# A change to a kernel

A Trainium2 kernel in raw Bass. Each change is traced through the code before it is run; then its result is given, and at the end why.

## The inputs

From the reference program:

~~~python
kernel_name = 'mk_conv_seq_d1_conv_nchw256_r4_849ad8'
_drawn_inputs = setup_inputs
def setup_inputs(seed: int=0):
    np.random.seed(seed)
    _w = jnp.asarray
    def _rec_inputs():
        import jax
        import jax.numpy as jnp
        _gk = jax.random.key(seed)
        x = -0.0003957 + 1 * jax.random.normal(jax.random.fold_in(_gk, 1), (16, 64, 56, 56), jnp.float32)
        return x
    x = _rec_inputs()
    def _L0_conv_setup():
        import jax, jax.numpy as jnp
        import numpy as np
        EPS = 1e-05
        CG_GROUPS = 4
        CG_ALPHA = 2.0
        def conv3x3(x, w, stride=1):
            return jax.lax.conv_general_dilated(x, w, window_strides=(stride, stride), padding=((1, 1), (1, 1)), dimension_numbers=('NCHW', 'OIHW', 'NCHW'))
        def qconv_cg(x, w, theta):
            cin = x.shape[1]
            base = cin // CG_GROUPS
            yp = conv3x3(x[:, :base], w[:, :base])
            yr = conv3x3(x[:, base:], w[:, base:])
            d = jax.nn.sigmoid(CG_ALPHA * (yp - theta[None, :, None, None]))
            return yp + d * yr
        def bn(x, gamma, beta, mean, var):
            inv = gamma * jax.lax.rsqrt(var + EPS)
            return x * inv[None, :, None, None] + (beta - mean * inv)[None, :, None, None]
        key = jax.random.key(seed)
        k0, k1, k2 = jax.random.split(key, 3)
        C = 64
        x = jax.random.normal(k0, (16, C, 56, 56), jnp.float32)
        scale = 1.0 / np.sqrt(C * 9)
        w_a = jax.random.normal(k1, (C, C, 3, 3), jnp.float32) * scale
        w_b = jax.random.normal(k2, (C, C, 3, 3), jnp.float32) * scale
        z = jnp.zeros((C,), jnp.float32)
        o = jnp.ones((C,), jnp.float32)
        return dict(x=x, w_a=w_a, theta_a=z, gamma_a=o, beta_a=z, mean_a=z, var_a=o, w_b=w_b, theta_b=z, gamma_b=o, beta_b=z, mean_b=z, var_b=o)
    _L0_conv_all = _L0_conv_setup()
    _L0_conv_in = {k: v for k, v in _L0_conv_all.items() if k in ('w_a', 'theta_a', 'gamma_a', 'beta_a', 'mean_a', 'var_a', 'w_b', 'theta_b', 'gamma_b', 'beta_b', 'mean_b', 'var_b')}
    del _L0_conv_all
    return {'x': x, 'L0_conv_w_a': _L0_conv_in['w_a'], 'L0_conv_theta_a': _L0_conv_in['theta_a'], 'L0_conv_gamma_a': _L0_conv_in['gamma_a'], 'L0_conv_beta_a': _L0_conv_in['beta_a'], 'L0_conv_mean_a': _L0_conv_in['mean_a'], 'L0_conv_var_a': _L0_conv_in['var_a'], 'L0_conv_w_b': _L0_conv_in['w_b'], 'L0_conv_theta_b': _L0_conv_in['theta_b'], 'L0_conv_gamma_b': _L0_conv_in['gamma_b'], 'L0_conv_beta_b': _L0_conv_in['beta_b'], 'L0_conv_mean_b': _L0_conv_in['mean_b'], 'L0_conv_var_b': _L0_conv_in['var_b']}
def setup_inputs(seed=0):
    import zlib
    import numpy as np
    out = dict(_drawn_inputs(seed))
    spreads = {'L0_conv_theta_a': (0.0, 0.428),
     'L0_conv_gamma_a': (1.0, 0.2),
     'L0_conv_beta_a': (0.0, 0.1),
     'L0_conv_mean_a': (0.0, 0.1),
     'L0_conv_var_a': (1.0, 0.2),
     'L0_conv_theta_b': (0.0, 0.352),
     'L0_conv_gamma_b': (1.0, 0.2),
     'L0_conv_beta_b': (0.0, 0.1),
     'L0_conv_mean_b': (0.0, 0.1),
     'L0_conv_var_b': (1.0, 0.2)}
    factors = {}
    for name, (base, spread) in spreads.items():
        noise = np.random.default_rng([zlib.crc32(name.encode()), seed]).standard_normal(out[name].shape)
        drawn = base * np.exp(spread * noise) if base else spread * noise
        out[name] = jnp.asarray(drawn.astype(out[name].dtype))
    for name, factor in factors.items():
        out[name] = (out[name] * factor).astype(out[name].dtype)
    return out
~~~

## The kernel

This version passes the check below. Parts that the changes do not touch are left out, as marked.

~~~python
from contextlib import ExitStack
import concourse.bass as bass
from concourse import mybir
ALU = mybir.AluOpType
ACT = mybir.ActivationFunctionType
F32 = mybir.dt.float32
F32R = mybir.dt.float32r
P = 128
EPS = 1e-5
ALPHA = 2.0
GROUPS = 4
TAPS = 3
BANK = 512
GR = 16
ROWS = 2 * GR
BLK, BLK_B = 8, 9
SHORT, SHORT_PAIRS = 7, 2
YR_BANKS, YP_BANKS = 5, 3
TURNS = ((0, 1, 2, 3), (0, 3, 2, 1), (1, 0, 3, 2), (2, 1, 0, 3))
ROUND = len(TURNS)
OFFSET = (20, 0, 6, 12)
EARLY = 3
WARM = 10
W_BANK, W_STEPS = 4, (40, 50)
XH_IMGS, X_IMGS, H_IMGS, MIX, OUT_RING = 4, 6, 4, 4, 4
MARGIN = 8
AHEAD, SOON = 8, 4
def gated_conv_pair_kernel(nc, x, w_a, theta_a, gamma_a, beta_a, mean_a, var_a,
                           w_b, theta_b, gamma_b, beta_b, mean_b, var_b, out):
    B, C, H, W = x.shape
    assert C == GROUPS * GR and GROUPS * ROWS == P and B % 2 == 0
    SLOTS = H // 2
    XS = SLOTS + 1
    PITCH = W + 1
    HALF = BLK // 2
    HRING = H_IMGS * SLOTS
    EDGE = BLK
    assert BLK_B * PITCH - 1 <= BANK and SLOTS == 3 * BLK + HALF == 3 * BLK_B + 1 and B % EDGE == 0
    a_slots = []
    for pair in range(B // 2):
        size = SHORT if pair < SHORT_PAIRS else BLK
        for img in (2 * pair, 2 * pair + 1):
# ... lines 43 to 46 left out
    NA = len(a_slots)
    a_of = {(img, t): n for n, parts in enumerate(a_slots) for img, first, k in parts
            for t in range(first, first + k)}
    NB, NE = 3 * B, B // EDGE
    second = []
    for img in range(B):
# ... lines 53 to 55 left out
    second[-4:] = [second[-3], second[-2], second[-4], second[-1], ("e", 1)]
    def b_slots(n):
        return n // 3, 1 + n % 3 * BLK_B, BLK_B
    def a_needed(blk):
        kind, n = blk
        if kind == "e":
            return a_of[(n + 1) * EDGE - 1, SLOTS - 1] + 1
        img, s0, k = b_slots(n)
        return max(a_of[img, t] for t in range(s0 - 1, s0 + k)) + 1
    order, place = [], {}
# ... lines 66 to 68 left out
        ready = nb < len(second) and na >= a_needed(second[nb]) and place["a", a_needed(second[nb]) - 1] + MARGIN <= n
        blk = second[nb] if na == NA or ready and order[-1][0] == "a" else ("a", na)
        place[blk] = n
        order.append(blk)
    TOTAL = len(order)
    assert TOTAL % ROUND == 0
    def turn(g, b):
        return TURNS[g].index(b % ROUND)
    def visited(g, visit):
        return visit // ROUND * ROUND + TURNS[g][visit % ROUND]
    def visits(g, b):
        return b // ROUND * ROUND + turn(g, b) + 1
    def bank_groups(b):
        return sorted(range(1, GROUPS), key=lambda g: turn(g, b) * 18 + OFFSET[g])
    def group_before(g, b):
        if g == 0 or g == bank_groups(b)[0]:
            return None
        return bank_groups(b)[bank_groups(b).index(g) - 1]
    def slots_of(blk):
        kind, n = blk
        return BLK_B if kind == "b" else EDGE if kind == "e" else sum(k for img, t, k in a_slots[n])
    def leading(blk):
        return 1 - slots_of(blk) % 2
    second_of = {blk: n for n, blk in enumerate(second)}
    def residual_done(img):
        return second_of["b", 3 * img + 2] + 1
    edge_sources = [n for n, parts in enumerate(a_slots) if parts[0][1] == 0 or parts[0][1] + parts[0][2] == SLOTS]
    chunks = []
    for parts in a_slots:
        img, t, k = parts[0]
        last = XS if t + k + HALF >= SLOTS else t + k + 1
        chunks.append((img, t + 1 if t else 0, last) if len(parts) == 1 else None)
    def chunks_needed(n):
        return sum(c is not None for c in chunks[:n + 1])
    with ExitStack() as ctx:
        def sb(name, shape, dt=F32):
            return ctx.enter_context(nc.sbuf_tensor(name, shape, dt))
        def sem(name):
            return ctx.enter_context(nc.semaphore(name))
        x32 = sb("x32", [P, X_IMGS * XS, W])
        x_hi = sb("x_hi", [P, XH_IMGS, 1 + XS * PITCH + 1], F32R)
        x_lo = sb("x_lo", [P, XH_IMGS, 1 + XS * PITCH + 1], F32R)
        h_hi = sb("h_hi", [P, 1 + HRING * PITCH + 1], F32R)
        h_lo = sb("h_lo", [P, 1 + HRING * PITCH + 1], F32R)
        mix = sb("mix", [P, MIX, BLK_B * W])
        rows_out = sb("rows_out", [P, OUT_RING, BLK_B * W])
        EDGE_COLS = 1 + EDGE * PITCH + 1
        NAT, PAD = C * TAPS * TAPS, (TAPS + 1) * TAPS * C * 2
        early = sb("early", [P, 2 * (NAT + PAD)])
# ... lines 118 to 122 left out
        e_lo = sb("e_lo", [P, 2, EDGE_COLS], F32R)
        x_edge = early[:, 0:EDGE * W]
# ... lines 125 to 138 left out
        inv = sb("inv", [P, 2])
        mi = sb("mi", [P, 2])
        shift = sb("shift", [P, 2])
        gate_bias = sb("gate_bias", [P, 2])
        psum_flat = ctx.enter_context(nc.psum_tensor("acc", [P, 8 * BANK], F32))
# ... lines 144 to 162 left out
        hpads_zero = sem("hpads_zero")
        x_first = [sem(f"x_first{n}") for n in range(2)]
        x_landed = [sem(f"x_landed{n}") for n in range(X_IMGS)]
        xhi_ready = sem("xhi_ready")
        xlo_ready = sem("xlo_ready")
        visit_done = [sem(f"visit_done{g}") for g in range(GROUPS)]
        gate_ready = sem("gate_ready")
        gated_ready = sem("gated_ready")
        mixed_ready = sem("mixed_ready")
        h_ready = sem("h_ready")
        hhi_ready = sem("hhi_ready")
        hlo_ready = sem("hlo_ready")
        resid_ready = sem("resid_ready")
        out_ready = sem("out_ready")
        out_stored = [sem(f"out_stored{n}") for n in range(OUT_RING)]
        wedge_zero = sem("wedge_zero")
# ... lines 179 to 181 left out
        x_edge_landed = [sem(f"x_edge_landed{n}") for n in range(NE)]
        def slots(tile, t, k):
            return tile[:, 1 + t * PITCH:1 + (t + k) * PITCH].rearrange("p (s w) -> p s w", w=PITCH)
        def rows_of(bank, blk):
            first, k = bank * BANK, slots_of(blk)
            if leading(blk):
                at = psum_flat[:, first:first + k * PITCH]
            elif bank:
                at = psum_flat[:, first - 1:first - 1 + k * PITCH]
            else:
                return psum_flat[:, 0:k * PITCH].rearrange("p (s w) -> p s w", w=PITCH)[:, :, :W]
            return at.rearrange("p (s w) -> p s w", w=PITCH)[:, :, 1:]
        def yr_rows(b):
            return rows_of(b % YR_BANKS, order[b])
        def yp_rows(b):
            return rows_of(YR_BANKS + b % YP_BANKS, order[b])
        def mixed(b):
            return mix[:, b % MIX, 0:slots_of(order[b]) * W]
        def mix_rows(b):
            return mixed(b).rearrange("p (s w) -> p s w", w=W)
        def in_middle(tile, n):
            parts = a_slots[n]
            img, s, k = parts[0]
            t = (img % H_IMGS) * SLOTS + s
            if len(parts) == 1:
                return slots(tile, t, k)[:, :, 1:1 + W]
            pair = slots(tile, (img % H_IMGS) * SLOTS, 2 * SLOTS).rearrange("p (i s) w -> p i s w", i=2)
            return pair[:, :, s:s + k, 1:1 + W]
        def as_block(tile, n):
            if len(a_slots[n]) == 1:
                return tile.rearrange("p (s w) -> p s w", w=W)
            return tile.rearrange("p (i s w) -> p i s w", i=2, w=W)
        def x_chunk(n):
            img, s0, s1 = chunks[n]
            t = (img % X_IMGS) * XS
            return x32[:, t + s0:t + s1, :]
        def split_chunk(tile, n):
            img, s0, s1 = chunks[n]
            return slots(tile[:, img % XH_IMGS], s0, s1 - s0)[:, :, 1:1 + W]
        def edges_kept(eng, n):
            img, t, k = a_slots[n][0]
            img += len(a_slots[n]) - 1
            if n in edge_sources and img >= H_IMGS:
                kept = a_of[img - H_IMGS, t if t == 0 else SLOTS - 1]
                eng.wait_ge(edges_ready, 2 * (edge_sources.index(kept) + 1))
        block = ctx.enter_context(nc.Block())
        x_rows = x.rearrange("b c (s q) w -> b q c s w", q=2)
        out_rows = out.rearrange("b c (s q) w -> b q c s w", q=2)
        def rows_at(tile, slot0, dram, img, q, s0, s1):
            if q == 0:
                lo, hi, back = max(s0, 1), s1, 1
            else:
                lo, hi, back = s0, min(s1, SLOTS), 0
            return tile[q:P:2, slot0 + lo:slot0 + hi, :], dram[img, 1 - q, :, lo - back:hi - back, :]
        def load_x(eng, img, s0, s1, done, parities=(0, 1)):
            for q in parities:
                to, src = rows_at(x32, (img % X_IMGS) * XS, x_rows, img, q, s0, s1)
                eng.dma_start(to, src).then_inc(done, 16)
        @block.sync
        def _(sp):
            def stored(m):
                return out_stored[m % OUT_RING]
            def store(m):
                kind, n = second[m]
                sp.wait_ge(out_ready, m + 1)
                if kind == "e":
                    for q, row in ((0, H - 1), (1, 0)):
                        sp.dma_start(out[n * EDGE:(n + 1) * EDGE, :, row].rearrange("b c w -> c b w"),
                                     rows_out[q:P:2, m % OUT_RING, 0:EDGE * W].rearrange("p (b w) -> p b w", w=W)
                                     ).then_inc(stored(m), 16)
                    return
                img, s0, k = b_slots(n)
                for q in range(2):
                    sp.dma_start(out_rows[img, 1 - q, :, s0 - 1 + q:s0 - 1 + q + k],
                                 rows_out[q:P:2, m % OUT_RING].rearrange("p (s w) -> p s w", w=W)
                                 ).then_inc(stored(m), 16)
            def load_x_edge(n):
                for q, row in ((0, H - 1), (1, 0)):
                    sp.dma_start(x_edge[q:P:2].rearrange("p (b w) -> p b w", w=W),
                                 x[n * EDGE:(n + 1) * EDGE, :, row].rearrange("b c w -> c b w")
                                 ).then_inc(x_edge_landed[n], 16)
            sp.dma_start(w_nat[0].rearrange("o i a b -> o (i a b)"),
                         w_a.rearrange("o i a b -> o (i a b)")).then_inc(w_landed[0], 16)
            sp.wait_ge(xpads_zero, 1)
            load_x(sp, 0, 0, SHORT + 1, x_first[0], (0,))
            load_x(sp, 0, SHORT + 1, XS, x_landed[0])
            sp.wait_ge(xpads_zero, 2)
            load_x(sp, 1, 0, SHORT + 1, x_first[1])
            sp.dma_start(w_nat[1].rearrange("o i a b -> o (i a b)"),
                         w_b.rearrange("o i a b -> o (i a b)")).then_inc(w_landed[1], 16)
            load_x(sp, 1, SHORT + 1, XS, x_landed[1])
            for img in range(2, X_IMGS):
                load_x(sp, img, 0, XS, x_landed[img])
            sp.wait_ge(wt_ready, 4)
            load_x_edge(0)
            for m, (kind, n) in enumerate(second):
                if kind == "b" and n % 3 == 0 and 0 < n and n // 3 - 1 + X_IMGS < B:
                    img = n // 3 - 1
                    sp.wait_ge(resid_ready, residual_done(img))
                    load_x(sp, img + X_IMGS, 0, XS, x_landed[img % X_IMGS])
                if kind == "b" and n == 3 * EDGE + 6:
                    sp.wait_ge(resid_ready, second_of["e", 0] + 1)
                    load_x_edge(1)
                store(m)
            for n in range(OUT_RING):
                sp.wait_ge(out_stored[n], 32 * len(range(n, len(second), OUT_RING)))
        @block.gpsimd
        def _(pool):
            nc.gpsimd.memset(h_lo[:, 0:BANK].bitcast(F32), 0.0).then_inc(zeros_ready, 1)
            nc.gpsimd.memset(ident[:], 0.0).then_inc(ident_ready, 1)
            pool.wait_ge(ident_ready, 1)
            nc.gpsimd.affine_select(out=ident[:], in_=ident[:], compare_op=ALU.not_equal, fill=1.0,
                                    base=0, pattern=[[-1, C]], channel_multiplier=1
                                    ).then_inc(ident_ready, 1)
            rows = [theta_a, gamma_a, beta_a, mean_a, var_a, theta_b, gamma_b, beta_b, mean_b, var_b]
            for n, v in enumerate(rows):
                pool.dma_start(prm_rows[n:n + 1, :], v.rearrange("(a c) -> a c", a=1)
                               ).then_inc(prm_landed, 16)
            for n, t in enumerate((h_hi, h_lo)):
                if t is h_lo:
                    pool.wait_ge(zeros_ready, 1)
                    pool.wait_ge(warm_done, 1)
                nc.gpsimd.memset(t[:, 0:1].bitcast(F32), 0.0)
                nc.gpsimd.memset(t[:, 1::PITCH].bitcast(F32), 0.0).then_inc(hpads_zero, 2)
            for n, t in enumerate((w_edge_hi, w_edge_lo)):
                nc.gpsimd.memset(t[:].bitcast(F32), 0.0).then_inc(wedge_zero, 1)
                pool.wait_ge(wedge_zero, n + 1)
                pool.wait_ge((whi_ready, wlo_ready)[n], 4)
                for c in range(2):
                    nc.gpsimd.tensor_copy(t[:, c * TAPS:(c + 1) * TAPS, c:P:2],
                                          (w_hi[1], w_lo[1])[n][:, c * TAPS:(c + 1) * TAPS, c:P:2]
                                          ).then_inc(wedge_ready, 1)
            for t in (e_hi, e_lo):
                nc.gpsimd.memset(t[:].bitcast(F32), 0.0).then_inc(ecols_zero, 1)
            pool.wait_ge(ecols_zero, 2)
            for n in edge_sources:
                img, s, k = a_slots[n][0]
                if img == EDGE and s == 0:
                    for g in range(GROUPS):
                        pool.wait_ge(visit_done[g], visits(g, place["e", 0]))
                pair = len(a_slots[n])
                for tile, h, ready in ((e_hi, h_hi, hhi_ready), (e_lo, h_lo, hlo_ready)):
                    pool.wait_ge(ready, n + 1)
                    at, to = (SLOTS - 1, tile[:, 0]) if s else (0, tile[:, 1])
                    src = slots(h, (img % H_IMGS) * SLOTS, pair * SLOTS).rearrange("p (i s) w -> p i s w", i=pair)
                    nc.gpsimd.tensor_copy(slots(to, img % EDGE, pair), src[:, :, at]).then_inc(edges_ready, 1)
        @block.tensor
        def _(pe):
            def weights(k, c, bank):
                pe.wait_ge(wpad_ready, 4 * k + 3 + c)
                pe.wait_ge(wpad_odd_ready, 2 * k + 1 + c)
                for dx in range(TAPS):
                    to = psum[:, bank, dx * P:(dx + 1) * P].rearrange("p (c q) -> p q c", q=2)
                    for mq in range(2):
                        last = pe.transpose(
                            to[:, mq], w_pad[k][:, 2 * c - mq + 1, dx].rearrange("o i q -> o (i q)"),
                            ident[:])
                last.then_inc(wt_ready, 1)
# ... lines 340 to 364 left out
            def sums(bank, blk):
                kind, n = blk
                to = psum[:, bank, 0:slots_of(blk) * PITCH - 1 + leading(blk)]
                if kind == "a" and len(a_slots[n]) == 2:
                    return to.rearrange("p (i w) -> p i w", i=2)
                return to
            UNITS = 2 * TAPS * 3
            SPARE = SHORT * PITCH - 1
            def unit(g, b, u):
                kind, n = blk = order[b]
                hi, lo = {"a": (w_hi[0], w_lo[0]), "b": (w_hi[1], w_lo[1]), "e": (w_edge_hi, w_edge_lo)}[kind]
                kind3, tap = divmod(u, 2 * TAPS)
                part, w = ((0, hi), (0, lo), (1, hi))[kind3]
                c, dx = divmod(tap, TAPS)
                bank = YR_BANKS + b % YP_BANKS if g == 0 else b % YR_BANKS
                alone = g == 0
                return pe.matmul(sums(bank, blk), w[g * ROWS:(g + 1) * ROWS, tap],
                                 moving(blk, part, c, dx, g),
                                 start=(u == 0 and (alone or g == bank_groups(b)[0])),
                                 stop=(u == UNITS - 1 and (alone or g == bank_groups(b)[-1])))
            def begins(g, visit):
                return UNITS * visit + (0 if g == 0 and visit < EARLY else OFFSET[g])
            steps = {}
            for g in (1, 2, 3, 0):
                for visit in range(TOTAL):
                    for u in range(UNITS):
                        steps.setdefault(begins(g, visit) + u, []).append((g, visit, u))
            for step in sorted(steps):
# ... lines 393 to 403 left out
                for g in (2, 3):
                    if step < OFFSET[g]:
                        if step == 0:
                            pe.wait_ge(xhi_ready, 1)
                            pe.wait_ge(whi_ready, 1)
                        pe.matmul(psum[:, g - 1, 0:SPARE], w_hi[0][g * ROWS:(g + 1) * ROWS, 0],
                                  x_hi[g * ROWS:(g + 1) * ROWS, 0, 1:1 + SPARE], start=True, stop=True)
                for g, visit, u in steps[step]:
                    b = visited(g, visit)
                    kind, n = blk = order[b]
                    if u == 0 and g == bank_groups(b)[0]:
                        if kind == "a":
                            pe.wait_ge(xhi_ready, chunks_needed(n))
                            if n == 0:
                                pe.wait_ge(whi_ready, 1)
                        else:
                            pe.wait_ge(hhi_ready, a_needed((kind, n)))
                            if (kind, n) == ("b", 0):
                                pe.wait_ge(hpads_zero, 4)
                            if kind == "e":
                                pe.wait_ge(edges_ready, 2 * (edge_sources.index(a_needed(blk) - 1) + 1))
                                pe.wait_ge(wedge_ready, 4)
                        if b >= YR_BANKS:
                            pe.wait_ge(gated_ready, b - YR_BANKS + 1)
                    if b == 0 and g == 1 and u == TAPS:
                        pe.wait_ge(whi_ready, 2)
                    if b == 0 and g == 1 and u == 2 * TAPS:
                        pe.wait_ge(wlo_ready, 2)
                    if u == 4 * TAPS and g == bank_groups(b)[0]:
                        if kind == "a":
                            pe.wait_ge(xlo_ready, chunks_needed(n))
                        else:
                            pe.wait_ge(hlo_ready, a_needed((kind, n)))
                    if u == 0 and group_before(g, b):
                        pe.wait_ge(visit_done[group_before(g, b)], visits(group_before(g, b), b))
                    if g == 0 and u == 0 and b >= YP_BANKS:
                        pe.wait_ge(mixed_ready, b - YP_BANKS + 1)
                    if g == 0 and u == 0 and b == 1:
                        pe.wait_ge(wlo_ready, 2)
                    if g == 0 and u == 0 and b == 2:
# ... lines 444 to 448 left out
                    if u == UNITS - 1:
                        mm.then_inc(visit_done[g], 1)
        @block.scalar
        def _(act):
            def weights_hi(k, c, bank):
                act.wait_ge(wt_ready, 2 * k + c + 1)
                nc.scalar.activation(w_hi[k][:, c * TAPS:(c + 1) * TAPS].rearrange("p t m -> p (t m)"),
                                     psum[:, bank, 0:TAPS * P], ACT.Copy).then_inc(whi_ready, 1)
            def weights_odd(k):
                act.wait_ge(w_landed[k], 16)
                for lo, hi in ((0, 2), (2, 3)):
                    nc.scalar.activation(w_pad[k][:, lo:hi, :, :, 1],
                                         w_nat[k][:, :, lo:hi].rearrange("o i a b -> o a b i"),
                                         ACT.Copy).then_inc(wpad_odd_ready, 1)
            def split_hi(n):
                if chunks[n] is None:
                    return
                img, s0, s1 = chunks[n]
                if img < 2 and s0 == 0:
                    act.wait_ge(x_first[img], 32)
                elif s0 == (SHORT + 1 if img < 2 else 0):
                    act.wait_ge(x_landed[img % X_IMGS], 32 * (img // X_IMGS + 1))
                nc.scalar.activation(split_chunk(x_hi, n), x_chunk(n), ACT.Copy).then_inc(xhi_ready, 1)
            act.wait_ge(xpads_zero, 1)
            load_x(nc.scalar, 0, 0, SHORT + 1, x_first[0], (1,))
            weights_odd(0)
            act.wait_ge(xcols_zero, 1)
            split_hi(0)
            for c in range(2):
                weights_hi(0, c, 6 + c)
            for n in range(1, SOON):
                split_hi(n)
            weights_odd(1)
            act.wait_ge(rvar_ready, 2)
            nc.scalar.activation(rstd0[:], rvar[:], ACT.Sqrt).then_inc(rstd0_ready, 1)
            for n in range(SOON, AHEAD - 2):
                split_hi(n)
            for c in range(2):
                weights_hi(1, c, W_BANK)
                split_hi(AHEAD - 2 + c)
            act.wait_ge(consts_ready, 1)
            def gate(b):
                kind, n = order[b]
                k = 0 if kind == "a" else 1
                act.wait_ge(visit_done[0], visits(0, b))
                if b >= MIX:
                    was, m = order[b - MIX]
                    if was == "a":
                        act.wait_ge(hlo_ready, m + 1)
                    else:
                        act.wait_ge(resid_ready, second_of[was, m] + 1)
                nc.scalar.activation(mix_rows(b), yp_rows(b), ACT.Sigmoid, scale=ALPHA,
                                     bias=gate_bias[:, k:k + 1]).then_inc(gate_ready, 1)
            def finish(b):
                kind, n = order[b]
                if kind == "a":
                    act.wait_ge(mixed_ready, b + 1)
                    nc.scalar.activation(mixed(b), mixed(b), ACT.Relu, scale=inv[:, 0:1],
                                         bias=shift[:, 0:1]).then_inc(h_ready, 1)
                    if n == 0:
                        act.wait_ge(hpads_zero, 4)
                    act.wait_ge(h_ready, n + 1)
                    edges_kept(act, n)
                    nc.scalar.activation(in_middle(h_hi, n), as_block(mixed(b), n), ACT.Copy
                                         ).then_inc(hhi_ready, 1)
                    return
                m = second_of[kind, n]
                act.wait_ge(resid_ready, m + 1)
                rows = rows_out[:, m % OUT_RING, 0:slots_of(order[b]) * W]
                nc.scalar.activation(rows, rows, ACT.Relu, bias=shift[:, 1:2]).then_inc(out_ready, 1)
            def split_ahead(b):
                kind, n = order[b]
                if kind == "a" and n + AHEAD < NA:
                    split_hi(n + AHEAD)
            for first in range(0, TOTAL, ROUND):
                for b in range(first, first + 3):
                    gate(b)
                for b in range(first, first + 2):
                    finish(b)
                gate(first + 3)
                for b in range(first + 2, first + 4):
                    finish(b)
                for b in range(first, first + 4):
                    split_ahead(b)
        @block.vector
        def _(dve):
            def zero_x_pads(lo, hi):
                pads = x32[:, lo * XS:hi * XS].rearrange("p (i s) w -> p i s w", s=XS)
                nc.vector.memset(pads[:, :, 0:XS:XS - 1, :], 0.0).then_inc(xpads_zero, 1)
            zero_x_pads(0, 1)
            zero_x_pads(1, X_IMGS)
# ... lines 540 to 543 left out
            def weights_even(k):
                for q in range(2):
                    nc.vector.memset(w_pad[k][:, TAPS * q, :, :, q], 0.0).then_inc(wpad_ready, 1)
                dve.wait_ge(w_landed[k], 16)
                for lo, hi in ((0, 1), (1, 3)):
                    nc.vector.tensor_copy(w_pad[k][:, lo + 1:hi + 1, :, :, 0],
                                          w_nat[k][:, :, lo:hi].rearrange("o i a b -> o a b i")
                                          ).then_inc(wpad_ready, 1)
            weights_even(0)
            def weights_lo(k, c, bank):
                dve.wait_ge(whi_ready, 2 * k + c + 1)
                part = w_hi[k][:, c * TAPS:(c + 1) * TAPS].rearrange("p t m -> p (t m)")
                nc.vector.tensor_tensor(w_lo[k][:, c * TAPS:(c + 1) * TAPS].rearrange("p t m -> p (t m)"),
                                        psum[:, bank, 0:TAPS * P], part.bitcast(F32),
                                        ALU.subtract).then_inc(wlo_ready, 1)
            chain = [0]
            def link(ins):
                chain[0] += 1
                ins.then_inc(prm_chain, 1)
                dve.wait_ge(prm_chain, chain[0])
            def batch_norms():
                dve.wait_ge(prmT_ready, 1)
                nc.vector.tensor_copy(prm[:].rearrange("p k n -> p (k n)"), psum[:, 7, 0:10]
                                      ).then_inc(rvar_ready, 1)
                dve.wait_ge(rvar_ready, 1)
                theta, gamma, beta, mean, var = (prm[:, :, n] for n in range(5))
                link(nc.vector.tensor_scalar(veps[:], var, EPS, None, ALU.add))
                nc.vector.reciprocal(rvar[:], veps[:]).then_inc(rvar_ready, 1)
                dve.wait_ge(rstd0_ready, 1)
                link(nc.vector.tensor_tensor(sq[:], rstd0[:], rstd0[:], ALU.mult))
                link(nc.vector.tensor_tensor(corr[:], sq[:], veps[:], ALU.mult))
# ... lines 575 to 581 left out
            def split_lo(n):
                if chunks[n] is None:
                    return
                dve.wait_ge(xhi_ready, chunks_needed(n))
                nc.vector.tensor_tensor(split_chunk(x_lo, n), x_chunk(n), split_chunk(x_hi, n).bitcast(F32),
                                        ALU.subtract).then_inc(xlo_ready, 1)
            for c in range(2):
                weights_lo(0, c, 6 + c)
            split_lo(0)
            split_lo(1)
            dve.wait_ge(prm_landed, 160)
            for q in range(2):
                nc.vector.tensor_copy(prm_dup[:, :, q], prm_rows[:]).then_inc(prmdup_ready, 1)
            for n in range(2, SOON):
                split_lo(n)
# ... lines 597 to 603 left out
            def gated(b):
                dve.wait_ge(gate_ready, b + 1)
                last = bank_groups(b)[-1]
                dve.wait_ge(visit_done[last], visits(last, b))
                nc.vector.tensor_tensor(mix_rows(b), mix_rows(b), yr_rows(b), ALU.mult).then_inc(gated_ready, 1)
            def summed(b):
                dve.wait_ge(gated_ready, b + 1)
                nc.vector.tensor_tensor(mix_rows(b), mix_rows(b), yp_rows(b), ALU.add).then_inc(mixed_ready, 1)
            def residual(b):
                kind, n = order[b]
                m = second_of[kind, n]
                dve.wait_ge(mixed_ready, b + 1)
                if m >= OUT_RING:
                    dve.wait_ge(out_stored[m % OUT_RING], 32 * (m // OUT_RING))
                if kind == "e":
                    dve.wait_ge(x_edge_landed[n], 32)
                    was = x_edge[:, :]
                else:
                    img, s, k = b_slots(n)
                    t = (img % X_IMGS) * XS + s
                    was = x32[:, t:t + k, :].rearrange("p s w -> p (s w)")
                nc.vector.scalar_tensor_tensor(rows_out[:, m % OUT_RING, 0:slots_of(order[b]) * W], mixed(b),
                                               inv[:, 1:2], was, ALU.mult, ALU.add).then_inc(resid_ready, 1)
            def low_parts(b):
                kind, n = order[b]
                dve.wait_ge(hhi_ready, n + 1)
                edges_kept(dve, n)
                nc.vector.tensor_tensor(in_middle(h_lo, n), as_block(mixed(b), n),
                                        in_middle(h_hi, n).bitcast(F32), ALU.subtract
                                        ).then_inc(hlo_ready, 1)
            def leave(b):
                if order[b][0] == "a":
                    low_parts(b)
                else:
                    residual(b)
            def split_ahead(b):
                kind, n = order[b]
                if kind == "a" and n + AHEAD < NA:
                    split_lo(n + AHEAD)
            for first in range(0, TOTAL, ROUND):
                for b in range(first, first + 3):
                    gated(b)
                    summed(b)
                for b in range(first, first + 2):
                    leave(b)
                gated(first + 3)
                summed(first + 3)
                for b in range(first + 2, first + 4):
                    leave(b)
                for b in range(first, first + 4):
                    split_ahead(b)
_PARAMS = [f"L0_conv_{n}_{c}" for c in "ab" for n in ("w", "theta", "gamma", "beta", "mean", "var")]
_INS = ["x"] + _PARAMS
def kernel(**inputs):
    import numpy as _np
    import concourse.bacc as _bacc
    from concourse import mybir as _mybir
    from concourse.bass_utils import run_bass_kernel_spmd as _run
    nc = _bacc.Bacc("TRN2", target_bir_lowering=False, num_devices=1)
    arrays, args = {}, []
    for name in _INS:
        a = _np.ascontiguousarray(inputs[name])
        arrays[f"in_{name}_dram"] = a
        args.append(nc.dram_tensor(f"in_{name}_dram", a.shape, _mybir.dt.from_np(a.dtype), kind="ExternalInput").ap())
    shape = inputs["x"].shape
    args.append(nc.dram_tensor("out_0_dram", shape, _mybir.dt.from_np(_np.dtype("float32")), kind="ExternalOutput").ap())
    gated_conv_pair_kernel(nc, *args)
    r = _run(nc, [arrays], core_ids=[0])
    return r.results[0]["out_0_dram"]
~~~

## The check

Each version is built for the chip and then run in the instruction-level simulator with its race detector on. The run must end, and the outputs must be finite and agree with the reference within bounds. A version can fail by a data race, a semaphore race, a deadlock, NaN or inf, wrong values, a read of memory that it has not written, or a refusal by the build. The simulator fills memory that was never written with NaN and refuses most reads of bytes that still belong to an earlier tile.

## Change 1, to the kernel above

~~~diff
--- before.py
+++ after.py
@@ -18,11 +18,10 @@
 YR_BANKS, YP_BANKS = 5, 3
 TURNS = ((0, 1, 2, 3), (0, 3, 2, 1), (1, 0, 3, 2), (2, 1, 0, 3))
 ROUND = len(TURNS)
-OFFSET = (20, 0, 6, 12)
-EARLY = 3
-WARM = 10
+OFFSET = (0, 0, 6, 12)
+WARM = 8
 W_BANK, W_STEPS = 4, (40, 50)
-XH_IMGS, X_IMGS, H_IMGS, MIX, OUT_RING = 4, 6, 4, 4, 4
+XH_IMGS, X_IMGS, H_IMGS, MIX, Z_RING, OUT_RING = 4, 5, 4, 4, 4, 4
 MARGIN = 8
 AHEAD, SOON = 8, 4
 def gated_conv_pair_kernel(nc, x, w_a, theta_a, gamma_a, beta_a, mean_a, var_a,
@@ -92,6 +91,7 @@
     second_of = {blk: n for n, blk in enumerate(second)}
     def residual_done(img):
         return second_of["b", 3 * img + 2] + 1
+    BY_TWO = len(second) - 2
     edge_sources = [n for n, parts in enumerate(a_slots) if parts[0][1] == 0 or parts[0][1] + parts[0][2] == SLOTS]
     chunks = []
     for parts in a_slots:
@@ -111,6 +111,7 @@
         h_hi = sb("h_hi", [P, 1 + HRING * PITCH + 1], F32R)
         h_lo = sb("h_lo", [P, 1 + HRING * PITCH + 1], F32R)
         mix = sb("mix", [P, MIX, BLK_B * W])
+        z = sb("z", [P, Z_RING, BLK * W])
         rows_out = sb("rows_out", [P, OUT_RING, BLK_B * W])
         EDGE_COLS = 1 + EDGE * PITCH + 1
         NAT, PAD = C * TAPS * TAPS, (TAPS + 1) * TAPS * C * 2
@@ -163,16 +164,17 @@
         hpads_zero = sem("hpads_zero")
         x_first = [sem(f"x_first{n}") for n in range(2)]
         x_landed = [sem(f"x_landed{n}") for n in range(X_IMGS)]
+        xhi0_ready = sem("xhi0_ready")
         xhi_ready = sem("xhi_ready")
         xlo_ready = sem("xlo_ready")
         visit_done = [sem(f"visit_done{g}") for g in range(GROUPS)]
         gate_ready = sem("gate_ready")
         gated_ready = sem("gated_ready")
-        mixed_ready = sem("mixed_ready")
-        h_ready = sem("h_ready")
+        za_ready = sem("za_ready")
+        zb_ready = sem("zb_ready")
+        summed_ready = sem("summed_ready")
         hhi_ready = sem("hhi_ready")
         hlo_ready = sem("hlo_ready")
-        resid_ready = sem("resid_ready")
         out_ready = sem("out_ready")
         out_stored = [sem(f"out_stored{n}") for n in range(OUT_RING)]
         wedge_zero = sem("wedge_zero")
@@ -199,6 +201,10 @@
             return mix[:, b % MIX, 0:slots_of(order[b]) * W]
         def mix_rows(b):
             return mixed(b).rearrange("p (s w) -> p s w", w=W)
+        def z_of(n):
+            return z[:, n % Z_RING, 0:slots_of(("a", n)) * W]
+        def out_of(m):
+            return rows_out[:, m % OUT_RING, 0:slots_of(second[m]) * W]
         def in_middle(tile, n):
             parts = a_slots[n]
             img, s, k = parts[0]
@@ -237,24 +243,21 @@
             for q in parities:
                 to, src = rows_at(x32, (img % X_IMGS) * XS, x_rows, img, q, s0, s1)
                 eng.dma_start(to, src).then_inc(done, 16)
+        def store_half(eng, m, q):
+            kind, n = second[m]
+            if kind == "e":
+                to = out[n * EDGE:(n + 1) * EDGE, :, 0 if q else H - 1].rearrange("b c w -> c b w")
+            else:
+                img, s0, k = b_slots(n)
+                to = out_rows[img, 1 - q, :, s0 - 1 + q:s0 - 1 + q + k]
+            eng.dma_start(to, rows_out[q:P:2, m % OUT_RING, 0:slots_of(second[m]) * W].rearrange(
+                "p (s w) -> p s w", w=W)).then_inc(out_stored[m % OUT_RING], 16)
         @block.sync
         def _(sp):
-            def stored(m):
-                return out_stored[m % OUT_RING]
             def store(m):
-                kind, n = second[m]
                 sp.wait_ge(out_ready, m + 1)
-                if kind == "e":
-                    for q, row in ((0, H - 1), (1, 0)):
-                        sp.dma_start(out[n * EDGE:(n + 1) * EDGE, :, row].rearrange("b c w -> c b w"),
-                                     rows_out[q:P:2, m % OUT_RING, 0:EDGE * W].rearrange("p (b w) -> p b w", w=W)
-                                     ).then_inc(stored(m), 16)
-                    return
-                img, s0, k = b_slots(n)
-                for q in range(2):
-                    sp.dma_start(out_rows[img, 1 - q, :, s0 - 1 + q:s0 - 1 + q + k],
-                                 rows_out[q:P:2, m % OUT_RING].rearrange("p (s w) -> p s w", w=W)
-                                 ).then_inc(stored(m), 16)
+                for q in range(1 if m >= BY_TWO else 2):
+                    store_half(sp, m, q)
             def load_x_edge(n):
                 for q, row in ((0, H - 1), (1, 0)):
                     sp.dma_start(x_edge[q:P:2].rearrange("p (b w) -> p b w", w=W),
@@ -277,10 +280,10 @@
             for m, (kind, n) in enumerate(second):
                 if kind == "b" and n % 3 == 0 and 0 < n and n // 3 - 1 + X_IMGS < B:
                     img = n // 3 - 1
-                    sp.wait_ge(resid_ready, residual_done(img))
+                    sp.wait_ge(zb_ready, residual_done(img))
                     load_x(sp, img + X_IMGS, 0, XS, x_landed[img % X_IMGS])
                 if kind == "b" and n == 3 * EDGE + 6:
-                    sp.wait_ge(resid_ready, second_of["e", 0] + 1)
+                    sp.wait_ge(zb_ready, second_of["e", 0] + 1)
                     load_x_edge(1)
                 store(m)
             for n in range(OUT_RING):
@@ -321,7 +324,7 @@
                         pool.wait_ge(visit_done[g], visits(g, place["e", 0]))
                 pair = len(a_slots[n])
                 for tile, h, ready in ((e_hi, h_hi, hhi_ready), (e_lo, h_lo, hlo_ready)):
-                    pool.wait_ge(ready, n + 1)
+                    pool.wait_ge(ready, (n + 1) * (2 if tile is e_lo else 1))
                     at, to = (SLOTS - 1, tile[:, 0]) if s else (0, tile[:, 1])
                     src = slots(h, (img % H_IMGS) * SLOTS, pair * SLOTS).rearrange("p (i s) w -> p i s w", i=pair)
                     nc.gpsimd.tensor_copy(slots(to, img % EDGE, pair), src[:, :, at]).then_inc(edges_ready, 1)
@@ -383,7 +386,7 @@
                                  start=(u == 0 and (alone or g == bank_groups(b)[0])),
                                  stop=(u == UNITS - 1 and (alone or g == bank_groups(b)[-1])))
             def begins(g, visit):
-                return UNITS * visit + (0 if g == 0 and visit < EARLY else OFFSET[g])
+                return UNITS * visit + OFFSET[g]
             steps = {}
             for g in (1, 2, 3, 0):
                 for visit in range(TOTAL):
@@ -404,7 +407,7 @@
                 for g in (2, 3):
                     if step < OFFSET[g]:
                         if step == 0:
-                            pe.wait_ge(xhi_ready, 1)
+                            pe.wait_ge(xhi0_ready, 1)
                             pe.wait_ge(whi_ready, 1)
                         pe.matmul(psum[:, g - 1, 0:SPARE], w_hi[0][g * ROWS:(g + 1) * ROWS, 0],
                                   x_hi[g * ROWS:(g + 1) * ROWS, 0, 1:1 + SPARE], start=True, stop=True)
@@ -413,9 +416,11 @@
                     kind, n = blk = order[b]
                     if u == 0 and g == bank_groups(b)[0]:
                         if kind == "a":
-                            pe.wait_ge(xhi_ready, chunks_needed(n))
                             if n == 0:
+                                pe.wait_ge(xhi0_ready, 1)
                                 pe.wait_ge(whi_ready, 1)
+                            else:
+                                pe.wait_ge(xhi_ready, chunks_needed(n) - 1)
                         else:
                             pe.wait_ge(hhi_ready, a_needed((kind, n)))
                             if (kind, n) == ("b", 0):
@@ -433,11 +438,16 @@
                         if kind == "a":
                             pe.wait_ge(xlo_ready, chunks_needed(n))
                         else:
-                            pe.wait_ge(hlo_ready, a_needed((kind, n)))
+                            pe.wait_ge(hlo_ready, 2 * a_needed((kind, n)))
                     if u == 0 and group_before(g, b):
                         pe.wait_ge(visit_done[group_before(g, b)], visits(group_before(g, b), b))
                     if g == 0 and u == 0 and b >= YP_BANKS:
-                        pe.wait_ge(mixed_ready, b - YP_BANKS + 1)
+                        pe.wait_ge(gate_ready, b - YP_BANKS + 1)
+                        was, m = order[b - YP_BANKS]
+                        if was == "a":
+                            pe.wait_ge(za_ready, m + 1)
+                        else:
+                            pe.wait_ge(zb_ready, second_of[was, m] + 1)
                     if g == 0 and u == 0 and b == 1:
                         pe.wait_ge(wlo_ready, 2)
                     if g == 0 and u == 0 and b == 2:
@@ -464,8 +474,8 @@
                 if chunks[n] is None:
                     return
                 img, s0, s1 = chunks[n]
-                if img < 2 and s0 == 0:
-                    act.wait_ge(x_first[img], 32)
+                if img == 1 and s0 == 0:
+                    act.wait_ge(x_first[1], 32)
                 elif s0 == (SHORT + 1 if img < 2 else 0):
                     act.wait_ge(x_landed[img % X_IMGS], 32 * (img // X_IMGS + 1))
                 nc.scalar.activation(split_chunk(x_hi, n), x_chunk(n), ACT.Copy).then_inc(xhi_ready, 1)
@@ -473,7 +483,6 @@
             load_x(nc.scalar, 0, 0, SHORT + 1, x_first[0], (1,))
             weights_odd(0)
             act.wait_ge(xcols_zero, 1)
-            split_hi(0)
             for c in range(2):
                 weights_hi(0, c, 6 + c)
             for n in range(1, SOON):
@@ -494,39 +503,39 @@
                 if b >= MIX:
                     was, m = order[b - MIX]
                     if was == "a":
-                        act.wait_ge(hlo_ready, m + 1)
+                        act.wait_ge(hlo_ready, 2 * (m + 1))
                     else:
-                        act.wait_ge(resid_ready, second_of[was, m] + 1)
+                        act.wait_ge(summed_ready, b - MIX + 1)
                 nc.scalar.activation(mix_rows(b), yp_rows(b), ACT.Sigmoid, scale=ALPHA,
                                      bias=gate_bias[:, k:k + 1]).then_inc(gate_ready, 1)
+                if kind == "a":
+                    if n >= Z_RING:
+                        act.wait_ge(summed_ready, place["a", n - Z_RING] + 1)
+                    nc.scalar.activation(z_of(n).rearrange("p (s w) -> p s w", w=W), yp_rows(b), ACT.Identity,
+                                         scale=inv[:, 0:1], bias=shift[:, 0:1]).then_inc(za_ready, 1)
             def finish(b):
                 kind, n = order[b]
+                act.wait_ge(summed_ready, b + 1)
                 if kind == "a":
-                    act.wait_ge(mixed_ready, b + 1)
-                    nc.scalar.activation(mixed(b), mixed(b), ACT.Relu, scale=inv[:, 0:1],
-                                         bias=shift[:, 0:1]).then_inc(h_ready, 1)
                     if n == 0:
                         act.wait_ge(hpads_zero, 4)
-                    act.wait_ge(h_ready, n + 1)
                     edges_kept(act, n)
-                    nc.scalar.activation(in_middle(h_hi, n), as_block(mixed(b), n), ACT.Copy
+                    nc.scalar.activation(in_middle(h_hi, n), as_block(mixed(b), n), ACT.Relu
                                          ).then_inc(hhi_ready, 1)
                     return
                 m = second_of[kind, n]
-                act.wait_ge(resid_ready, m + 1)
-                rows = rows_out[:, m % OUT_RING, 0:slots_of(order[b]) * W]
-                nc.scalar.activation(rows, rows, ACT.Relu, bias=shift[:, 1:2]).then_inc(out_ready, 1)
+                nc.scalar.activation(out_of(m), out_of(m), ACT.Relu, bias=shift[:, 1:2]).then_inc(out_ready, 1)
+                if m >= BY_TWO:
+                    act.wait_ge(out_ready, m + 1)
+                    store_half(nc.scalar, m, 1)
             def split_ahead(b):
                 kind, n = order[b]
                 if kind == "a" and n + AHEAD < NA:
                     split_hi(n + AHEAD)
             for first in range(0, TOTAL, ROUND):
-                for b in range(first, first + 3):
+                for b in range(first, first + ROUND):
                     gate(b)
-                for b in range(first, first + 2):
-                    finish(b)
-                gate(first + 3)
-                for b in range(first + 2, first + 4):
+                for b in range(first, first + ROUND):
                     finish(b)
                 for b in range(first, first + 4):
                     split_ahead(b)
@@ -582,9 +591,14 @@
             def split_lo(n):
                 if chunks[n] is None:
                     return
-                dve.wait_ge(xhi_ready, chunks_needed(n))
+                if n:
+                    dve.wait_ge(xhi_ready, chunks_needed(n) - 1)
+                else:
+                    dve.wait_ge(xhi0_ready, 1)
                 nc.vector.tensor_tensor(split_chunk(x_lo, n), x_chunk(n), split_chunk(x_hi, n).bitcast(F32),
                                         ALU.subtract).then_inc(xlo_ready, 1)
+            dve.wait_ge(x_first[0], 32)
+            nc.vector.tensor_copy(split_chunk(x_hi, 0), x_chunk(0)).then_inc(xhi0_ready, 1)
             for c in range(2):
                 weights_lo(0, c, 6 + c)
             split_lo(0)
@@ -606,51 +620,64 @@
                 last = bank_groups(b)[-1]
                 dve.wait_ge(visit_done[last], visits(last, b))
                 nc.vector.tensor_tensor(mix_rows(b), mix_rows(b), yr_rows(b), ALU.mult).then_inc(gated_ready, 1)
-            def summed(b):
-                dve.wait_ge(gated_ready, b + 1)
-                nc.vector.tensor_tensor(mix_rows(b), mix_rows(b), yp_rows(b), ALU.add).then_inc(mixed_ready, 1)
-            def residual(b):
+            def with_input(b):
                 kind, n = order[b]
+                if kind == "a":
+                    return
                 m = second_of[kind, n]
-                dve.wait_ge(mixed_ready, b + 1)
+                dve.wait_ge(visit_done[0], visits(0, b))
                 if m >= OUT_RING:
                     dve.wait_ge(out_stored[m % OUT_RING], 32 * (m // OUT_RING))
                 if kind == "e":
                     dve.wait_ge(x_edge_landed[n], 32)
-                    was = x_edge[:, :]
+                    was = x_edge.rearrange("p (s w) -> p s w", w=W)
                 else:
                     img, s, k = b_slots(n)
                     t = (img % X_IMGS) * XS + s
-                    was = x32[:, t:t + k, :].rearrange("p s w -> p (s w)")
-                nc.vector.scalar_tensor_tensor(rows_out[:, m % OUT_RING, 0:slots_of(order[b]) * W], mixed(b),
-                                               inv[:, 1:2], was, ALU.mult, ALU.add).then_inc(resid_ready, 1)
+                    was = x32[:, t:t + k, :]
+                nc.vector.scalar_tensor_tensor(out_of(m).rearrange("p (s w) -> p s w", w=W), yp_rows(b), inv[:, 1:2],
+                                               was, ALU.mult, ALU.add).then_inc(zb_ready, 1)
+            def summed(b):
+                kind, n = order[b]
+                dve.wait_ge(gated_ready, b + 1)
+                if kind == "a":
+                    dve.wait_ge(za_ready, n + 1)
+                    nc.vector.scalar_tensor_tensor(mixed(b), mixed(b), inv[:, 0:1], z_of(n), ALU.mult, ALU.add
+                                                   ).then_inc(summed_ready, 1)
+                else:
+                    m = second_of[kind, n]
+                    dve.wait_ge(zb_ready, m + 1)
+                    nc.vector.scalar_tensor_tensor(out_of(m), mixed(b), inv[:, 1:2], out_of(m), ALU.mult, ALU.add
+                                                   ).then_inc(summed_ready, 1)
             def low_parts(b):
                 kind, n = order[b]
+                if kind != "a":
+                    return
                 dve.wait_ge(hhi_ready, n + 1)
                 edges_kept(dve, n)
-                nc.vector.tensor_tensor(in_middle(h_lo, n), as_block(mixed(b), n),
-                                        in_middle(h_hi, n).bitcast(F32), ALU.subtract
-                                        ).then_inc(hlo_ready, 1)
-            def leave(b):
-                if order[b][0] == "a":
-                    low_parts(b)
-                else:
-                    residual(b)
+                images = len(a_slots[n])
+                for i in range(images):
+                    part = [in_middle(h_lo, n), as_block(mixed(b), n), in_middle(h_hi, n).bitcast(F32)]
+                    if images == 2:
+                        part = [t[:, i] for t in part]
+                    nc.vector.scalar_tensor_tensor(part[0], part[1], 0.0, part[2], ALU.max, ALU.subtract
+                                                   ).then_inc(hlo_ready, 2 // images)
             def split_ahead(b):
                 kind, n = order[b]
                 if kind == "a" and n + AHEAD < NA:
                     split_lo(n + AHEAD)
             for first in range(0, TOTAL, ROUND):
                 for b in range(first, first + 3):
+                    with_input(b)
+                for b in range(first, first + 3):
                     gated(b)
                     summed(b)
-                for b in range(first, first + 2):
-                    leave(b)
+                with_input(first + 3)
                 gated(first + 3)
                 summed(first + 3)
-                for b in range(first + 2, first + 4):
-                    leave(b)
-                for b in range(first, first + 4):
+                for b in range(first, first + ROUND):
+                    low_parts(b)
+                for b in range(first, first + ROUND):
                     split_ahead(b)
 _PARAMS = [f"L0_conv_{n}_{c}" for c in "ab" for n in ("w", "theta", "gamma", "beta", "mean", "var")]
 _INS = ["x"] + _PARAMS
~~~

### Trace

1. The diff, hunk by hunk.
- Constants: `OFFSET[0]` 20 to 0, `EARLY` dropped, `WARM` 8, `X_IMGS` 6 to 5, new `Z_RING` 4.
- `BY_TWO = len(second) - 2`; new buffer `z`, 4 x 448 floats per partition; helpers `z_of`, `out_of`.
- Semaphores: `xhi0_ready`, `za_ready`, `zb_ready`, `summed_ready` come; `mixed_ready`, `h_ready`, `resid_ready` go.
- `store_half` replaces the two store loops; the last two blocks store parity 1 from ACT.
- SP: loads of x and the x edge wait on `zb_ready`.
- Pool and PE: `hlo_ready` values doubled; the PE's wait before reusing a yp bank becomes gate plus `za_ready` or `zb_ready`.
- ACT: chunk 0's split leaves; `gate` also writes `z`; `finish` splits with Relu; all four gates precede all four finishes.
- DVE: copies chunk 0; `with_input`, `summed` and `low_parts` are rewritten; the round is reordered.

2. Chunk 0. `nc.vector.tensor_copy(split_chunk(x_hi, 0), x_chunk(0))` follows `dve.wait_ge(x_first[0], 32)`, which covers both parities. `split_lo(0)` and the PE wait on `xhi0_ready`. Every later `xhi_ready` count is reduced by one: ACT starts at `split_hi(1)`, so chunk 1 is count 1, matching `chunks_needed(1) - 1`. This closes.

3. `hlo_ready`. A single block adds 2 once and a paired one adds 1 twice, so block n ends at 2(n+1). `gate`, Pool and PE all use that doubled value. `t[:, i]` selects one image from the 4-D views. The low part is max(mix, 0) minus h_hi, which agrees with Relu in `finish`. This closes.

4. Arithmetic. For "a": z = inv*yp + shift, then summed = inv*(gate*yr) + z. For "b": inv*yp + x, then + inv*(gate*yr), then Relu with shift. These equal the former expressions. `z` is reused only after `summed_ready` of the block four a's earlier. `out_of` is rewritten only after `out_stored` reaches 32*(m//4).

5. The final stores. `BY_TWO` is 48, since `second` has 48 + 2 entries. For m = 48 and 49, SP issues q=0 and ACT issues q=1 after `act.wait_ge(out_ready, m + 1)`. The slot totals are unchanged, so SP's last waits are met.

6. Group 0 with offset 0. Could the PE block itself? For a round starting at step 72r, g0 visits F+k at 72r + 18k and needs the gate of F+k-3. Block F-1's yr ends at group 3's step 72r+11, so `summed(F-1)` and the previous round's `low_parts` can follow that. The g0 visit of F+3 at 72r+54 needs gate(F), which is reachable. An hlo wait of F's first group comes at 72r+12, just after. No cycle here.

7. The yp bank. In a "b" block, ACT's Sigmoid and DVE's `with_input` both wait only on `visit_done[0]` and then read the same bank. The Trainium skill's PSUM page states that ScalarE-read against VectorE-read on one bank and quadrant also collides on the chip. Both are reads, so no data order is broken; whether the detector flags such a pair is not shown by any line. This stays an open suspicion.

8. Space. `x32` loses 29 x 56 x 4 = 6496 bytes and `z` adds 7168, so growth is 672 bytes. The total cannot be formed because declarations are left out.

9. `X_IMGS = 5`. An image now needs image-5's residual to be finished before it is loaded. Does the order of blocks permit that? Lines 43 to 46, 53 to 55 and 66 to 68 are left out; the block counts follow from printed code. Slots per image are 28. The first two pairs use size 7: images 0 to 3 are a0 to a15. Later pairs have three blocks of 8 per image and one shared half block, for 7 per pair. The shared block has no chunk (`chunks` gives None), and the third block's chunk runs to XS to cover it, so it follows both images. Then a16-18 are image 4, a19-21 image 5, a22 shared; a23-25 image 6, a26-28 image 7, a29 shared; a30-32 image 8, a33-35 image 9. 58 + 50 = 108 blocks agrees with the assert on ROUND.

10. Running the printed selection: while "a" blocks remain, a second block is taken only after an "a", with its last source placed 8 or more earlier. a0 to a8 fill positions 0 to 8. b0 needs a1, 1+8 = 9, so b0 is at 9. Alternation follows: a_k at 2k-8, b_j at 2j+9. Checks: b9 at 27 needs a13 at 18; b11 at 31 needs a15 at 22, 30 <= 31. a20 is at 32.
 At 33, b12 covers slots 0 to 9 and needs a17 at 26; 34 > 33, so a21 goes there. Then b12 at 34, a22 at 35, b13 at 36 (a18 at 28), a23 at 37.
 b14 covers slots 18 to 27, hence needs a22: 35+8 = 43. So a24, a25, a26, a27, a28 take 38 to 42, and b14 is at 43.

11. First reloads. Image 5: `split_hi(19)` is issued after a11 (position 14), at the end of round 12-15. It needs b2 (13), whose `with_input` and `finish` precede that end, so SP passes store(2) and loads. Image 6 is split after a15 (22) and needs b5 (19). Image 7: after a18 (28), needs b8 (25). Image 8: after a22 (35), needs b11 (31). These all close.

12. Image 9. a25 is at position 39, so ACT reaches `split_hi(33)` at the end of round 36-39. That chunk has img 9, s0 0, and waits `x_landed[4]` for 32*(9//5+1) = 64. Image 4 gave 32. The other 32 come from SP's `load_x(sp, img + X_IMGS, ...)` at n = 15, img = 4. It waits on `zb_ready` at `residual_done(4)`, which counts b14, and follows `store(14)`, which waits on `out_ready` for b14.

13. Can b14 at position 43 finish without ACT? `finish(43)` is ACT's, in round 40-43, behind the blocked split. Also the PE's g0 visit of 43 waits for gate(40), likewise ACT's in that later round, so `with_input(43)` never gets `visit_done[0]`. The cycle is ACT on `x_landed[4]`, SP on b14, b14 on ACT.

14. Does the same hold with six slots? Then image 9 replaces image 3, whose b11 is at 31. Image 10 replaces image 4 and is split after a29 at 44, one position past b14. So six slots suffice here and five do not.

15. Weighing. The cycle in step 12 is independent of timing, given the block order inferred in step 9. The shared bank reads of step 7 occur earlier, from position 9, but are reads on both sides and possible rather than certain as a reported fault. The forecast is a hang with ACT waiting for image 9.

Verdict before the run: it deadlocks (chance of passing: 6 in 100).

### Result

The version failed with a data race.

~~~text
PsumBankConflict: PSUM bank conflict (core 0): Activation READ(acc) and the earlier DVE READ(acc) both use PSUM bank 5, partitions 0-31, and nothing orders them: the earlier instruction is DVE instruction #73 and engine Activation is only synchronized with DVE instructions through #66.
Prior Instruction I-9920 : DVE TensorScalarPtr wait:S[visit_done0]>=10 out=[dt.float32@rows_out_set:[[2016, 128], [1, 504]]] in=[dt.float32@acc_set+2560:[[4096, 128], [57, 9], [1, 56]], dt.float32@inv_set+1:[[2, 128], [1, 1]], dt.float32@x32_set+56:[[8120, 128], [1, 504]]] op0=AluOpType.mult reverse0=False op1=AluOpType.add reverse1=False apply_transpose=False is_tensor_scalar_addr=False is_scalar_tensor_tensor=True is_tensor_tensor_scan=False negate_second_output=False  update:S[zb_ready]++1
Current Instruction I-9107 : ACT Activation wait:S[hlo_ready]>=12 out=[dt.float32@mix_set+504:[[2016, 128], [1, 504]]] in=[dt.float32@acc_set+2560:[[4096, 128], [57, 9], [1, 56]], dt.float32@gate_bias_set+1:[[2, 128], [1, 1]], 2, 0] func=ActivationFunctionType.Sigmoid  update:S[gate_ready]++1
~~~

## Trying a fix

Step 7 named this pair: at b = 9, DVE #73 in `with_input` waits `visit_done0` >= 10, ACT's Sigmoid `hlo_ready` >= 12, and nothing orders their reads of bank 5. Step 12 names a second fault behind it, image 9 under `X_IMGS` 5; both are mended.

~~~diff
--- before.py
+++ after.py
@@ -22,5 +22,5 @@
 WARM = 8
 W_BANK, W_STEPS = 4, (40, 50)
-XH_IMGS, X_IMGS, H_IMGS, MIX, Z_RING, OUT_RING = 4, 5, 4, 4, 4, 4
+XH_IMGS, X_IMGS, H_IMGS, MIX, Z_RING, OUT_RING = 4, 6, 4, 4, 4, 4
 MARGIN = 8
 AHEAD, SOON = 8, 4
@@ -627,4 +627,5 @@
                 m = second_of[kind, n]
                 dve.wait_ge(visit_done[0], visits(0, b))
+                dve.wait_ge(gate_ready, b + 1)
                 if m >= OUT_RING:
                     dve.wait_ge(out_stored[m % OUT_RING], 32 * (m // OUT_RING))
~~~

`gate_ready` at b + 1 puts the Sigmoid's read before DVE's. That gate needs only earlier rounds of DVE work and the g0 visit already awaited, so no cycle arises. Six slots let image 9 replace image 3, whose last block is at 31. The main risk is space: `x32` regains 6496 bytes beside the 7168 of `z`, and left-out declarations hide the total, though likely it fits. A later race remains possible. Chance of passing: 77 in 100.

The patched version passed the check.

The run confirms, in the simulator and not on a chip, that `dve.wait_ge(gate_ready, b + 1)` cures the conflict, giving up the overlap of DVE's read with the Sigmoid, and that six x slots fit. The cut to five slots is given up; "both are mended" is unproven for `X_IMGS`, since this run had six slots. That hang, and the 31 in the forecast, rest on a block order inferred over left-out lines.

## Why change 1 failed

The deciding rule is in the Trainium skill's PSUM page: two engines on one bank and quadrant collide, reads against reads included. It reports the error and mostly wrong data for colliding readers, so a chip whose reads overlapped would be harmed.

Before the change, DVE read yp only in `summed`, behind `gated_ready`, and `gated` began with `dve.wait_ge(gate_ready, b + 1)`. A "b" or "e" block has no second ACT read of yp, so the same wait in `with_input` is enough.

The trace in hindsight. Step 7 found the exact pair and the page that covers it, then set it aside: "Both are reads, so no data order is broken; whether the detector flags such a pair is not shown by any line." That was no ground for setting it aside: the page it cites counts two reads as a collision, so they need an order too. Step 15 itself dated the pair to position 9, well before the hang it placed in round 36-39. It should have ranked first.

Step 7's "both wait only on `visit_done[0]`" is also inexact. The Sigmoid carries an `hlo_ready` wait as well, which still does not cover DVE #73.

Steps 9 to 13, the hang at image 9, recount consistently: a25 at 39, b14 at 43, `x_landed[4]` at 64. They rest on an inferred block order, and the failing version stopped before reaching that point. The patched version has six x slots, so its pass agrees with step 14 on six but neither confirms nor refutes the hang with five.

To carry over. When a change adds a PSUM read, or moves one to another engine or ahead of a wait it stood behind, check that something orders it against every other engine's access to that bank and quadrant, reads included; a shared wait on the producing matmul orders neither reader against the other.
